# A change to a kernel

A Trainium2 kernel in raw Bass for eight cores. Each change is traced through the code before it is run; then its result is given, and at the end why.

## The inputs

From the reference program:

~~~python
kernel_name = 'mk_sandwich_d2_jaxref_1024_3d51f4'
~~~

The reference program's inputs, by name, type and shape, before any split over the cores:

~~~text
L0_attn_x: float32 [8, 2048, 1024]
L0_attn_W_DQ: float32 [1024, 256]
L0_attn_W_UQ: float32 [256, 1024]
L0_attn_W_QR: float32 [256, 512]
L0_attn_W_DKV: float32 [1024, 256]
L0_attn_W_UK: float32 [256, 1024]
L0_attn_W_UV: float32 [256, 1024]
L0_attn_W_KR: float32 [1024, 32]
L0_attn_W_O: float32 [1024, 1024]
L0_ffn_w1: float32 [4096, 1024]
L0_ffn_b1: float32 [4096]
L0_ffn_w2: float32 [1024, 4096]
L0_ffn_b2: float32 [1024]
L1_attn_mask: int32 [2, 2048]
L1_attn_q_w: float32 [1024, 1024]
L1_attn_q_b: float32 [1024]
L1_attn_k_w: float32 [1024, 1024]
L1_attn_k_b: float32 [1024]
L1_attn_v_w: float32 [1024, 1024]
L1_attn_v_b: float32 [1024]
L1_attn_out_w: float32 [1024, 1024]
L1_attn_out_b: float32 [1024]
L1_ffn_w_up: float32 [4096, 1024]
L1_ffn_w_down: float32 [1024, 4096]
~~~

## The kernel

This version passes the check below. Parts that the changes do not touch are left out, as marked.

~~~python
import math
import numpy as np
import ml_dtypes
import concourse.bass as bass
import concourse.mybir as mybir
from concourse.bass_utils import run_bass_kernel_spmd
F32 = mybir.dt.float32
BF16 = mybir.dt.bfloat16
I8 = mybir.dt.int8
AF = mybir.ActivationFunctionType
ALU = mybir.AluOpType
AX = mybir.AxisListType
S = 2048
D = 1024
NT = 16
NCH = 8
H = 16
DHR = 32
DLAT = 256
DFF = 4096
VW = H * 65
EPS_LN = 1e-5
EPS_RMS = 1e-8
EXP_SCALE = float(1.0 / math.sqrt(96.0))
CL_LO = float(np.float32(np.exp(np.float64(-160.0) / math.sqrt(96.0))))
BF = ml_dtypes.bfloat16
WIDTH = {F32: 4, BF16: 2, I8: 1}
def _rope_tables():
# ... lines 29 to 36 left out
    P = np.zeros((32, 32), dtype=BF)
# ... lines 38 to 41 left out
def _qr_perm():
    perm = []
    for h in range(H):
        perm += [h * 32 + 2 * k for k in range(16)]
        perm += [h * 32 + 2 * k + 1 for k in range(16)]
    return np.array(perm)
def _kr_perm():
    return np.array([2 * k for k in range(16)] + [2 * k + 1 for k in range(16)])
def _mask_tri():
    k = np.arange(128)[:, None]
    q = np.arange(128)[None, :]
    return np.ascontiguousarray((q >= k).astype(BF))
def _pieces(lo, hi, grid=512):
    out = []
    while lo < hi:
        n = min(hi - lo, grid - (lo % grid))
        out.append((lo, n))
        lo += n
    return out
class Region:
    def __init__(self, nc, at, end):
        self.nc, self.at, self.end = nc, at, end
    def take(self, name, parts, cols, dt):
        t = self.nc.alloc_sbuf_tensor_at(name, [parts, cols], dt, offset=self.at)
        self.at += -(-cols * WIDTH[dt] // 32) * 32
        assert self.at <= self.end, (name, self.at, self.end)
        return t
class Kern:
    pass
STATS = ("sum", "ssq", "mean", "var", "m2", "sqv", "rstd", "nmr", "r2")
SEMS = ("c_set c_ld x_ld w0_ld v_ssq0 v_sum0 a_sq0 v_st a_st a_lnx v_xq t_tp v_tp t_pre v_pre v_kr "
# ... lines 73 to 78 left out
def allocate(nc, k):
    base = 16512
    top = nc.sbuf_usable_end
    R = Region(nc, base, top)
# ... lines 83 to 86 left out
    k.ones_b = R.take("c_ones_b", 128, 128, BF16)
# ... lines 88 to 104 left out
    R = Region(nc, free, top)
# ... lines 106 to 124 left out
    R = Region(nc, mid, top)
# ... lines 126 to 136 left out
    R = Region(nc, free, top)
    k.w_ob = R.take("w_ob", 128, 8 * D, BF16)
    k.po = {"po0": [R.take(f"po0_{n}", 128, D, F32) for n in ("o0", "o1", "sq0", "sq1")]}
    for b in range(2):
        R = Region(nc, free, top)
# ... lines 142 to 156 left out
        R = Region(nc, mid, top)
# ... lines 158 to 167 left out
        R = Region(nc, mid + 24 * 2048, top)
# ... lines 169 to 171 left out
    R = Region(nc, free, top)
# ... lines 173 to 179 left out
    k.lnT1 = R.take("lnT1", 128, NCH * S, BF16)
# ... lines 181 to 184 left out
    k.sq1 = [R.take(f"sq1{i}", 128, 512, BF16) for i in range(2)]
    k.mx = R.take("mx", 128, 8, F32)
# ... lines 187 to 198 left out
    R = Region(nc, mid, top)
    k.pbuf1 = [R.take(f"pbuf1{i}", 128, 1024, BF16) for i in range(NP1)]
    k.acc1 = R.take("acc1", 128, 1024, F32)
    k.rden = R.take("rden", 128, 512, F32)
    k.attn1 = R.take("attn1", 128, NCH * S, BF16)
    R = Region(nc, after_alw, top)
# ... lines 205 to 208 left out
    k.psA = nc.alloc_psum_tensor("psA", [128, 2048], F32)
    k.psB = nc.alloc_psum_tensor("psB", [128, 2048], F32)
# ... lines 211 to 241 left out
        heads.append([s[0] for s in steps])
    flat = [it for hd in heads for it in hd]
    return heads, flat
def norm_plan(items):
    N = sum(it.kind == "exp" for it in items)
    M = len(items)
# ... lines 248 to 260 left out
def pv_count(head, block, causal):
    per = 24 if causal else 32
    half = block // 2
    if causal:
        return head * per + (8 if half == 0 else 24)
    return head * per + (16 if half == 0 else 32)
LN_BASE = {"ln0": 0, "lnq": 16, "ln1": 32, "lnd": 48}
def pe_transposes(e, k, tag):
    for t in range(NT):
        pe_transpose(e, k, tag, t)
def pe_transpose(e, k, tag, t):
    b = LN_BASE[tag]
    pt = k.tp_ps[t % 2]
    e.wait_ge(k.s["a_lnx"], b + t + 1)
    if t >= 2:
        e.wait_ge(k.s["v_tp"], b + t - 1)
    for c in range(NCH):
        m = e.transpose(pt[:, c * 128:(c + 1) * 128],
                        k.tp_ln[tag][t % 2][:, c * 128:(c + 1) * 128], k.identB[:])
    m.then_inc(k.s["t_tp"], 1)
def act_ln_apply(e, k, tag, scale, bias):
    b = LN_BASE[tag]
    for t in range(NT):
        if t >= 2:
            e.wait_ge(k.s["t_tp"], b + t - 1)
        e.activation(k.tp_ln[tag][t % 2][:], k.xs[:, t * D:(t + 1) * D], AF.Identity,
                     bias=bias[:, t:t + 1], scale=scale[:, t:t + 1]).then_inc(k.s["a_lnx"], 1)
def dve_tp_evac(e, k, tag, fmT, t, per=NT):
    b = LN_BASE[tag]
    e.wait_ge(k.s["t_tp"], b + t + 1)
    e.tensor_copy(fmT[:].rearrange("p (c k) -> p c k", k=per * 128)[:, :, (t % per) * 128:(t % per + 1) * 128],
                  k.tp_ps[t % 2].rearrange("p (c k) -> p c k", k=128)).then_inc(k.s["v_tp"], 1)
ST_BASE = {"ln0": 0, "lnq": 7, "lnd": 15}
def dve_stats(e, k, tag, nth):
# ... lines 295 to 301 left out
    e.wait_ge(k.s["a_st"], nth + 1)
    e.reciprocal(st["rstd"][:], st["sqv"][:]).then_inc(v, 1)
    e.wait_ge(v, b + 5)
    e.tensor_tensor(st["nmr"][:], st["mean"][:], st["rstd"][:], ALU.mult).then_inc(v, 1)
    e.wait_ge(v, b + 6)
    e.tensor_scalar(st["nmr"][:], st["nmr"][:], -1.0, None, ALU.mult).then_inc(v, 1)
def act_stats(e, k, tag):
    st = k.st[tag]
    e.wait_ge(k.s["v_st"], ST_BASE[tag] + 4)
    e.activation(st["sqv"][:], st["var"][:], AF.Sqrt, bias=k.eps[:]).then_inc(k.s["a_st"], 1)
PO_BASE_V = {"po0": 0, "po1": 176}
PO_BASE_A = {"po0": 0, "po1": 48}
PO_V, PO_A = {"po0": 11, "po1": 11}, {"po0": 3, "po1": 3}
PO_NEXT = {"po0": "lnq", "po1": "lnd"}
def po_taken(k, tag, n):
    return k.s["v_ch"], PO_BASE_V[tag] + (n - 1) * PO_V[tag] + 1
def dve_post(e, k, tag, n, i, psum, bias):
    st, po, v, a = k.st["po"], k.po[tag], k.s["v_ch"], k.s["a_ch"]
    b, ab = PO_BASE_V[tag] + n * PO_V[tag], PO_BASE_A[tag] + n * PO_A[tag]
    o, sq0, sq1 = po[n % 2], po[2], po[3]
# ... lines 322 to 329 left out
    e.wait_ge(v, b)
    e.reduce_sum(st["sum"][:, i:i + 1], o[:], axis=AX.X).then_inc(v, 1)
    e.wait_ge(a, ab + 2)
    e.reduce_sum(st["ssq"][:, i:i + 1], sq0[:], axis=AX.X).then_inc(v, 1)
    e.wait_ge(v, b + 1)
    e.tensor_scalar(st["mean"][:, i:i + 1], st["sum"][:, i:i + 1], 1.0 / D, None, ALU.mult).then_inc(v, 1)
# ... lines 336 to 341 left out
    e.wait_ge(a, ab + 3)
    e.reciprocal(st["rstd"][:, i:i + 1], st["sqv"][:, i:i + 1]).then_inc(v, 1)
    e.wait_ge(v, b + 7)
    e.tensor_scalar(sq1[:], o[:], st["mean"][:, i:i + 1], st["rstd"][:, i:i + 1],
                    ALU.subtract, ALU.mult).then_inc(v, 1)
    e.wait_ge(v, b + 8)
    x = k.xs[:, i * D:(i + 1) * D]
    e.tensor_tensor(x, x, sq1[:], ALU.add).then_inc(v, 1)
    e.wait_ge(v, b + 9)
    e.reduce_sum(k.st[PO_NEXT[tag]]["sum"][:, i:i + 1], x, axis=AX.X).then_inc(v, 1)
def act_post(e, k, tag, n, i):
    st, po, v, a = k.st["po"], k.po[tag], k.s["v_ch"], k.s["a_ch"]
# ... lines 354 to 378 left out
def l0_sync(e, k):
    for dst, src in ((k.identB, "identB"), (k.identF, "identF"), (k.mask0, "mask0"),
                     (k.cos32, "cos32"), (k.sig32, "sig32"), (k.swap32, "swap32")):
        e.dma_start(out=dst[:], in_=k.h[src]).then_inc(k.s["c_ld"], 16)
    e.dma_start(out=k.xs[:].rearrange("p (t d) -> p t d", d=D),
                in_=k.h["x"].rearrange("(t p) d -> p t d", p=128)).then_inc(k.s["x_ld"], 16)
# ... lines 385 to 396 left out
    heads, _ = k.l0
# ... lines 398 to 417 left out
def l0_tensor(e, k):
# ... lines 419 to 436 left out
    for nq in range(4):
# ... lines 438 to 444 left out
    for nq in range(4):
        mm = e.matmul(k.psB[:, nq * 512:(nq + 1) * 512][0:32, :], k.swap32[:],
                      k.krr[:, nq * 512:(nq + 1) * 512], start=True, stop=True)
    mm.then_inc(k.s["t_pre"], 1)
    for kc in range(NT):
# ... lines 450 to 461 left out
    heads, flat = k.l0
    def project(it, h):
        f, base = it.kc, it.slot * 1024
        if it.kind == "sw":
            e.wait_ge(k.s["a_it"], flat[it.i - (3 if f == 0 else 3)].done[1])
        wb, wid, src, rows = {"qc": (k.w_uqb, 64, k.c_qb, 64), "qr": (k.w_qrb, 32, k.c_qb, 32),
                              "kc": (k.w_ukb, 64, k.c_kvb, 64), "sw": (None, 0, None, 32)}[it.kind]
        step = 512 if it.kind == "qr" else D
        for g in range(2):
            nq = f * 2 + g
            out = k.psA[:, base + g * 512: base + (g + 1) * 512][0:rows, :]
            if it.kind == "sw":
                mm = e.matmul(out, k.swap32[:], k.qraw[:, nq * 512:(nq + 1) * 512], start=True, stop=True)
            else:
                for lk in range(2):
                    mm = e.matmul(out, wb[:, lk * step + h * wid: lk * step + (h + 1) * wid],
                                  src[:, lk * S + nq * 512: lk * S + (nq + 1) * 512],
                                  start=(lk == 0), stop=(lk == 1))
        mm.then_inc(k.s["t_it"], 1)
    def slot_free(it):
        if it.i >= 2:
            sem, val = flat[it.i - 2].done
            e.wait_ge(k.s[sem], val)
# ... lines 485 to 488 left out
    for h in range(H):
        items = heads[h + 1]
        N = sum(it.kind == "exp" for it in items)
        M = len(items)
        ticks = norm_plan(items)
        qh, kh = k.qh[h % 2], k.kh[h % 2]
        made = {(x.kind, x.kc): x for x in heads[h]}
        def scores(it):
            slot_free(it)
            if it.kc == 0:
                e.wait_ge(k.s["a_it"], max(made["qc", it.half].done[1], made["kc", 0].done[1]))
                e.wait_ge(k.s[f"d_qr{it.half}"], 16 * (h + 1))
            if it.kc == 8:
                e.wait_ge(k.s["a_it"], made["kc", 1].done[1])
            base = it.slot * 1024
            for lo, nn in _pieces(base + it.q0 - it.half * 1024, base + 1024):
# ... lines 505 to 508 left out
        def pv(it):
            e.wait_ge(k.s["v_p"], it.e + 1)
            if it.kc == 0 and h:
                e.wait_ge(k.s["v_nm"], 4 * (h - 1) + 2 * it.half + 2)
            for gq, nn in _pieces(it.q0, it.q1):
                blk = gq // 512
                lo = it.pslot * 1024 + gq - it.half * 1024
                mm = e.matmul(k.psB[:, gq:gq + nn][0:65, :],
                              k.v0[:, it.kc * VW + h * 65: it.kc * VW + h * 65 + 65],
                              k.pbuf[:, lo:lo + nn],
                              start=(it.kc == 0), stop=(it.kc == min(15, blk * 4 + 3)))
            mm.then_inc(k.s["t_pv"], 1)
        def spread(b):
            e.wait_ge(k.s["v_r"], 4 * h + b + 1)
            e.wait_ge(k.s["a_sc"], 4 * h + b + 1)
            e.matmul(k.psB[0:64, b * 512:(b + 1) * 512], k.ones_f[0:1, 0:64], k.rrow[b % 2][:],
                     start=True, stop=True).then_inc(k.s["t_bc"], 1)
        for n in range(M + 2):
            if n < N:
# ... lines 528 to 543 left out
def l0_vector(e, k):
    e.memset(k.eps[:], EPS_LN).then_inc(k.s["c_set"], 1)
    e.memset(k.ones_f[:], 1.0).then_inc(k.s["c_set"], 1)
    e.memset(k.ones_b[:], 1.0).then_inc(k.s["c_set"], 1)
    e.memset(k.ones_cf[:], 1.0).then_inc(k.s["c_set"], 1)
    e.memset(k.nb80[:], float(-80.0 / math.sqrt(96.0))).then_inc(k.s["c_set"], 1)
    e.memset(k.v0[:].rearrange("p (k c) -> p k c", c=65)[:, :, 64:65], 1.0).then_inc(k.s["c_set"], 1)
    st = k.st["ln0"]
    e.wait_ge(k.s["x_ld"], 16)
    e.reduce_sum(st["sum"][:], k.xs[:].rearrange("p (t d) -> p t d", d=D), axis=AX.X).then_inc(k.s["v_sum0"], 1)
    for t in range(NT):
        e.wait_ge(k.s["a_sq0"], t + 1)
        e.reduce_sum(st["ssq"][:, t:t + 1], k.sq[t % 2][:], axis=AX.X).then_inc(k.s["v_ssq0"], 1)
    e.wait_ge(k.s["v_sum0"], 1)
    e.wait_ge(k.s["v_ssq0"], NT)
# ... lines 559 to 571 left out
    for hf in range(2):
# ... lines 573 to 575 left out
        e.tensor_tensor(k.scr1[:, 0:1024], k.krr[:, c0:c1], k.cos32[:, c0:c1], ALU.mult).then_inc(v, 1)
        e.tensor_tensor(k.kr_b[:, c0:c1], k.psB[:, c0:c1][0:32, :], k.sig32[:, c0:c1], ALU.mult).then_inc(v, 1)
        e.wait_ge(v, 3 * hf + 2)
        e.tensor_tensor(k.kr_b[:, c0:c1], k.scr1[:, 0:1024], k.kr_b[:, c0:c1], ALU.add).then_inc(v, 1)
    e.wait_ge(k.s["c_set"], 6)
    for kc in range(NT):
# ... lines 582 to 586 left out
    for h in range(-1, H):
        items = heads[h + 1]
        N = sum(it.kind == "exp" for it in items)
        M = len(items)
# ... lines 591 to 605 left out
        def rope(it):
# ... lines 607 to 618 left out
            e.tensor_tensor(k.qraw[:, c0:c1], k.scr1[:, 0:1024], k.qraw[:, c0:c1], ALU.add).then_inc(k.s["v_sf"], 2)
        def norm(what, b):
            g = 4 * h + b
            if what == "s1":
                e.wait_ge(k.s["t_pv"], pv_count(h, b, True))
                if g >= 2:
                    e.wait_ge(k.s["t_bc"], g - 1)
                e.reciprocal(k.rrow[b % 2][:], k.psB[64:65, b * 512:(b + 1) * 512]).then_inc(k.s["v_r"], 1)
                return
            e.wait_ge(k.s["t_bc"], g + 1)
            if h % 2 == 0:
                out = k.attn[0:64, (h // 2) * S + b * 512:(h // 2) * S + (b + 1) * 512]
            else:
                if h >= 3 and b == 0:
                    e.wait_ge(k.s["d_as"], 16 * (h // 2))
                out = k.astage[:, b * 512:(b + 1) * 512]
            e.tensor_tensor(out, k.scrA[b % 2][:], k.psB[0:64, b * 512:(b + 1) * 512],
                            ALU.mult).then_inc(k.s["v_nm"], 1)
# ... lines 637 to 650 left out
def l0_scalar(e, k):
# ... lines 652 to 662 left out
    for h in range(-1, H):
        items = heads[h + 1]
        M = len(items)
# ... lines 666 to 686 left out
        def stage(b):
            g = 4 * h + b
            e.wait_ge(k.s["t_pv"], pv_count(h, b, True))
            if g >= 2:
                e.wait_ge(k.s["v_nm"], g - 1)
            e.activation(k.scrA[b % 2][:], k.psB[0:64, b * 512:(b + 1) * 512],
                         AF.Identity).then_inc(k.s["a_sc"], 1)
# ... lines 694 to 704 left out
FF = (dict(tag="lnq", src1="w1t", src2="w2t"), dict(tag="lnd", src1="wupt", src2="wdnt"))
NW, NRAW, AHEAD = 6, 4, 4
TILES = (4, 5, 6, 7, 0, 1, 2, 3)
def ff_used(b, p, i):
    if i < 32:
        return "t_up", (b * 2 + p) * 32 + (i // 2) * 2 + 2
    oh, hp = divmod(i - 32, 16)
    return "t_dn", ((b * 2 + p) * 2 + oh) * 23 + (hp + 1 if hp < 15 else 23)
def ff_slot_loads(b, v):
    first = [64 + (s - 64) % NW for s in range(NW)]
    per = [len(range(f, 128, NW)) for f in first]
    s = v % NW
    return 16 * (b * per[s] + (v - first[s]) // NW + 1)
def ff_slot_stores(b, i):
    s = i % NW
    return 16 * (b * len(range(s, 64, NW)) + i // NW + 1)
def ff_source(k, b, i):
    if i < 32:
        hg, kh = divmod(i, 2)
        return k.h[FF[b]["src1"]][kh * 512:(kh + 1) * 512, hg * 256:(hg + 1) * 256].rearrange(
            "(k p) m -> p k m", p=128)
    oh, hp = divmod(i - 32, 16)
    return k.h[FF[b]["src2"]][hp * 256:(hp + 1) * 256, oh * 512:(oh + 1) * 512].rearrange(
        "(k p) m -> p k m", p=128)
# ... lines 729 to 784 left out
def ff_posts(b, p, x):
    return (p * 8 + x) * 2 if b == 0 else 32 + (p * 8 + x) * 3
# ... lines 787 to 802 left out
def ff_bank(k, tt):
    return k.psA[:, tt * 512:(tt + 1) * 512] if tt < 4 else k.psB[:, (tt - 4) * 512:(tt - 3) * 512]
def ff_pair(k, u):
    return (k.psA[:, 0:1024], k.psA[:, 1024:2048], k.psB[:, 1024:2048])[u % 3]
def ff_taken(k, b, p, oh, tt):
    x = TILES.index(tt)
    return k.s["a_o" if x % 2 == 0 else "v_o"], ((b * 2 + p) * 2 + oh) * 4 + x // 2 + 1
def ff_wait_unit(e, k, b, p, i):
    if p == 0:
        e.wait_ge(k.s["q2"], b * 64 + i + 1)
    else:
        v = 64 + i
        e.wait_ge(k.s[f"wl{v % NW}"], ff_slot_loads(b, v))
def ff_tensor(e, k, b):
# ... lines 817 to 822 left out
    else:
        e.wait_ge(*po_taken(k, "po1", NT))
        for wi in range(2):
# ... lines 826 to 828 left out
            e.matmul(k.psA[:, 0:64][0:1, :], k.ones_cf[:], k.alA[:, wi * 64:(wi + 1) * 64],
                     start=True, stop=True).then_inc(k.s["t_af"], 1)
            e.wait_ge(k.s["v_af"], 5 * wi + 4)
            e.matmul(k.psA[:, 0:1], k.ones_f[0:1, :], k.atot[:, 2 + wi:3 + wi],
                     start=True, stop=True).then_inc(k.s["t_af"], 1)
        e.wait_ge(k.s["v_af"], 10)
    for t in range(8):
# ... lines 836 to 866 left out
    def free(tt):
        if oh:
            e.wait_ge(*ff_taken(k, b, p, 0, tt))
        elif tt in (4, 5):
            if p:
                e.wait_ge(*ff_taken(k, b, p - 1, 1, tt))
            else:
                e.wait_ge(k.s["v_tp"], LN_BASE[FF[b]["tag"]] + NT)
        else:
            e.wait_ge(k.s[evac], b * 64 + p * 32 + {3: 30, 0: 31, 1: 32}[tt // 2])
    def tile(hc, tt):
        w = f.wb[(p * 64 + 32 + oh * 16 + hc // 2) % NW]
        if hc == 0:
            free(tt)
            if b == 0:
                e.matmul(ff_bank(k, tt), k.row0[:], k.B2R[:, oh * 512:(oh + 1) * 512], start=True, stop=False)
        return e.matmul(ff_bank(k, tt), f.hbuf[:, hc * 1024 + tt * 128:hc * 1024 + (tt + 1) * 128],
                        w[:, (hc % 2) * 512:(hc % 2 + 1) * 512], start=(hc == 0 and b == 1), stop=(hc == 31))
# ... lines 885 to 910 left out
def ff_quant1(e, k, b, f, i):
    e.wait_ge(k.s[f"wr{i % NRAW}"], 16 * (b * 16 + i // NRAW + 1))
    if i >= 2:
        e.wait_ge(k.s["q2"], b * 64 + i - 1)
    scale = 64.0 if b == 0 else k.ainv[0 if i < 32 else 1][:]
    e.tensor_scalar(f.wqi[i % 2][:], f.raw[i % NRAW][:], scale, None, ALU.mult).then_inc(k.s["v_q1"], 1)
def ff_quant2_free(e, k, b, i):
    e.wait_ge(k.s["v_q1"], b * 64 + i + 1)
    if i >= NW:
        sem, n = ff_used(b, 0, i - NW)
        e.wait_ge(k.s[sem], n)
        e.wait_ge(k.s[f"ws{i % NW}"], ff_slot_stores(b, i - NW))
def ff_quant2_act(e, k, b, f, i):
    ff_quant2_free(e, k, b, i)
    e.activation(f.wb[i % NW][:], f.wqi[i % 2][:], AF.Identity, scale=1.0 / 64.0).then_inc(k.s["q2"], 1)
def ff_quant2_dve(e, k, b, f, i):
    ff_quant2_free(e, k, b, i)
    e.tensor_scalar(f.wb[i % NW][:], f.wqi[i % 2][:], 1.0, -1.0, ALU.min, ALU.max).then_inc(k.s["q2"], 1)
def ff_half(f, p, oh, tt):
    mem = f.xT[p][:] if oh == 0 else f.hbuf[:, 23 * 1024:31 * 1024]
    return mem.bitcast(F32)[:, tt * 512:(tt + 1) * 512]
def ff_copy_out(e, k, b, f, p, oh, mine):
    for x, tt in enumerate(TILES):
        if x % 2 != mine:
            continue
        e.wait_ge(k.s["t_dn"], ((b * 2 + p) * 2 + oh) * 23 + 16 + x)
        if mine == 0:
            e.activation(ff_half(f, p, oh, tt), ff_bank(k, tt), AF.Identity).then_inc(k.s["a_o"], 1)
        else:
            e.tensor_copy(ff_half(f, p, oh, tt), ff_bank(k, tt)).then_inc(k.s["v_o"], 1)
def ff_half_stats(e, k, b, f, p, oh, x):
    tt = TILES[x]
    e.wait_ge(*ff_taken(k, b, p, oh, tt))
    e.bn_stats(k.bn[:, tt * 12 + oh * 6:tt * 12 + oh * 6 + 6], ff_half(f, p, oh, tt)).then_inc(k.s["v_bn"], 1)
    if oh:
        n = (b * 2 + p) * 16 + 9 + x
        e.wait_ge(k.s["v_bn"], n)
        if p or b:
            e.wait_ge(k.s["g_n"], (b * 2 + p) * 8)
        e.bn_aggr(k.mv[:, 2 * tt:2 * tt + 2], k.bn[:, tt * 12:tt * 12 + 12]).then_inc(k.s["v_ag"], 1)
# ... lines 951 to 966 left out
def ff_normalise(e, k, b, f, p, x):
    tt = TILES[x]
    e.wait_ge(k.s["g_n"], (b * 2 + p) * 8 + x + 1)
    for oh in range(2):
        o = ff_half(f, p, oh, tt)
        if oh == 0:
            e.wait_ge(*ff_taken(k, b, p, 0, tt))
        m = e.activation(o, o, AF.Identity, bias=k.nm[:, tt:tt + 1], scale=k.rs[:, tt:tt + 1])
    m.then_inc(k.s["a_n"], 1)
def ff_vector(e, k, b):
# ... lines 977 to 992 left out
    else:
        v = k.s["v_af"]
        for wi in range(2):
# ... lines 996 to 998 left out
            e.wait_ge(v, m + 1)
            e.reduce_sum(k.atot[:, wi:wi + 1], k.arow[:, wi * 64:(wi + 1) * 64], axis=AX.X).then_inc(v, 1)
            e.wait_ge(v, m + 2)
            e.reciprocal(k.atot[:, 2 + wi:3 + wi], k.atot[:, wi:wi + 1]).then_inc(v, 1)
            e.wait_ge(v, m + 3)
            e.tensor_scalar(k.atot[:, 2 + wi:3 + wi], k.atot[:, 2 + wi:3 + wi], float(D * DFF), None,
# ... lines 1005 to 1011 left out
    def quantise(t):
        if t >= 2:
            e.wait_ge(k.s["a_lnx"], LN_BASE[tag] + t - 1)
        e.tensor_scalar(k.xq_i8[t % 2][:], k.xs[:, t * D:(t + 1) * D], st["mean"][:, t:t + 1],
                        st["r2"][:, t:t + 1], ALU.subtract, ALU.mult).then_inc(k.s["v_xq"], 1)
    def weight(i):
        ff_quant1(e, k, b, f, i)
        if b == 1:
            ff_quant2_dve(e, k, b, f, i)
# ... lines 1021 to 1031 left out
    else:
# ... lines 1033 to 1037 left out
        e.wait_ge(v, sb + 9)
        e.reciprocal(k.small["lnd_scl"][:], k.lnd["sv"][:]).then_inc(v, 1)
        e.wait_ge(v, sb + 10)
        e.tensor_tensor(k.small["lnd_scl"][:], st["rstd"][:], k.small["lnd_scl"][:], ALU.mult).then_inc(v, 1)
# ... lines 1042 to 1049 left out
    for p in range(2):
        for hc in range(32):
            hg = hc // 2
            u = p * 32 + hc
            if p == 0 and hc % 2 == 0:
                weight(hc + AHEAD)
                weight(hc + AHEAD + 1)
                if 1 <= hg < 9 and b == 0:
                    quantise(7 + hg)
                if 3 <= hg < 11:
# ... lines 1060 to 1066 left out
            else:
# ... lines 1068 to 1072 left out
                else:
                    e.wait_ge(k.s["v_acc"], u)
                    e.tensor_tensor(k.acc[:], k.acc[:], k.sqd[u % 2][:], ALU.add).then_inc(k.s["v_acc"], 1)
            if p and 1 <= hc < 9:
                ff_add(e, k, b, f, 0, hc - 1)
        for oh in range(2):
            for hp in range(16):
                i = 32 + oh * 16 + hp + AHEAD
                if p == 0 and i < 64:
                    weight(i)
                if oh and hp < 8:
                    ff_half_stats(e, k, b, f, p, 0, hp)
                if b == 1 and oh and hp == 0:
                    e.wait_ge(k.s["t_rm"], p + 1)
                    if p:
# ... lines 1088 to 1094 left out
def ff_scalar(e, k, b):
# ... lines 1096 to 1106 left out
    def token_tile(t):
        if b == 0:
            e.wait_ge(k.s["v_xq"], t + 1)
        if t >= 2:
            e.wait_ge(k.s["t_tp"], LN_BASE[tag] + t - 1)
        if b == 0:
            e.activation(k.tp_ln[tag][t % 2][:], k.xq_i8[t % 2][:], AF.Identity,
                         scale=1.0 / 16.0).then_inc(k.s["a_lnx"], 1)
        else:
            e.activation(k.tp_ln[tag][t % 2][:], k.xs[:, t * D:(t + 1) * D], AF.Identity,
                         bias=k.small["lnd_nms"][:, t:t + 1], scale=k.small["lnd_scl"][:, t:t + 1]).then_inc(k.s["a_lnx"], 1)
    for t in range(8):
        token_tile(t)
        if b == 0 and t >= 4:
            ff_quant2_act(e, k, b, f, t - 4)
    for p in range(2):
        for hc in range(32):
            hg = hc // 2
            u = p * 32 + hc
            if p == 0 and hc % 2 == 0:
                if b == 0:
                    ff_quant2_act(e, k, b, f, hc + AHEAD)
                    ff_quant2_act(e, k, b, f, hc + AHEAD + 1)
                if 1 <= hg < 9:
                    token_tile(7 + hg)
            if p and hc == 0:
                e.wait_ge(k.s["t_dn"], (b * 2 + 1) * 2 * 23)
            if p and hc == 23:
                e.wait_ge(k.s["v_add"], b * 32 + 16)
            h = f.hbuf[:, hc * 1024:(hc + 1) * 1024]
# ... lines 1137 to 1139 left out
            else:
# ... lines 1141 to 1143 left out
                if u >= 2:
                    e.wait_ge(k.s["v_acc"], u - 1)
                e.activation(k.sqd[u % 2][:], h, AF.Square).then_inc(k.s["a_sq"], 1)
            if p and 1 <= hc < 9:
                ff_normalise(e, k, b, f, 0, hc - 1)
        for oh in range(2):
            for hp in range(16):
                i = 32 + oh * 16 + hp + AHEAD
                if b == 0 and p == 0 and i < 64:
                    ff_quant2_act(e, k, b, f, i)
            ff_copy_out(e, k, b, f, p, oh, 0)
    for x in range(8):
        ff_normalise(e, k, b, f, 1, x)
NP1 = 4
LAG1 = 2
def l1_fill():
    at = [[] for _ in range(64)]
    for m in range(64):
        at[m * 2 // 5 * 2].append((m // 8, m % 8))
    for u in range(8):
        at[53 + u].append((8 + u, None))
    return at
def l1_pv_at():
    at = [[] for _ in range(64 + LAG1 + 1)]
    for i in range(64):
        at[i // 2 * 2 + 3].append(i)
    return at
def l1_sync(e, k):
    e.wait_ge(k.s["v_mx"], NT)
    e.wait_ge(k.s["a_n"], NT)
    e.dma_start(out=k.qb_r[:], in_=k.h["qb"].rearrange("(c p) -> c p", p=128)).then_inc(k.s["l1b_ld"], 16)
    e.dma_start(out=k.kb_r[:], in_=k.h["kb"].rearrange("(c p) -> c p", p=128)).then_inc(k.s["l1b_ld"], 16)
    e.dma_start(out=k.vrow[:], in_=k.h["vb"].rearrange("(o d) -> o d", o=1)).then_inc(k.s["l1b_ld"], 16)
    for i in range(128):
        if i >= 2:
            e.wait_ge(k.s["v_ab"], i - 1)
        if i < 64:
            c, q = divmod(i, 8)
            src = k.h["wupt"][c * 128:(c + 1) * 128, q * 512:(q + 1) * 512]
        else:
            c, q = divmod(i - 64, 2)
            src = k.h["wdnt"][c * 128:(c + 1) * 128, q * 512:(q + 1) * 512]
        e.dma_start(out=k.alw[i % 2][:], in_=src).then_inc(k.s[f"al{i % 2}"], 16)
    e.wait_ge(k.s["v_at"], 32)
    e.dma_start(out=k.orow[:], in_=k.h["ob"].rearrange("(o d) -> o d", o=1)).then_inc(k.s["ob_ld"], 16)
def l1_gpsimd(e, k):
# ... lines 1190 to 1192 left out
    var = k.mvx[:].rearrange("p (t two) -> p t two", two=2)[:, :, 1]
    g, vv, rstd, nmr = k.s["g_l1"], k.small["ln1_vv"], k.small["ln1_rstd"], k.small["ln1_nmr"]
    e.tensor_scalar(vv[:], var, EPS_LN, None, ALU.add).then_inc(g, 1)
    e.wait_ge(g, 1)
    e.tensor_tensor(rstd[:], vv[:], k.nhalf[:], ALU.pow).then_inc(g, 1)
    e.wait_ge(g, 2)
    e.tensor_tensor(nmr[:], mean, rstd[:], ALU.mult).then_inc(g, 1)
    e.wait_ge(g, 3)
    e.tensor_scalar(nmr[:], nmr[:], -1.0, None, ALU.mult).then_inc(g, 1)
    e.memset(k.ones64[:], 1.0).then_inc(k.s["g_one"], 1)
    e.memset(k.half[:], 0.5).then_inc(k.s["g_one"], 1)
    e.wait_ge(k.s["g_one"], 2)
    for j in range(9):
        if j < 8:
            if j:
                e.wait_ge(k.s["t_f"], 16 * (j - 1) + 8)
            for w, src in ((k.qwb, "qwt"), (k.kwb, "kwt")):
                e.dma_start(out=w[:].rearrange("p (k m) -> p k m", m=128),
                            in_=k.h[src][:, j * 128:(j + 1) * 128].rearrange("(k p) m -> p k m", p=128)
                            ).then_inc(k.s["w_q"], 16)
            if j == 0:
                e.dma_start(out=k.vwT[:].rearrange("p (k m) -> p k m", m=D),
                            in_=k.h["vwt"].rearrange("(k p) m -> p k m", p=128)).then_inc(k.s["w_v"], 16)
        if j >= 1:
            if j >= 3:
                e.wait_ge(k.s["a_e"], 64 * (j - 2))
            e.wait_ge(k.s["v_m2"], j)
            e.tensor_tensor(k.root[:], k.mm2[:, 2:3], k.half[:], ALU.pow).then_inc(k.s["g_rt"], 1)
            e.wait_ge(k.s["g_rt"], j)
            e.tensor_scalar(k.negb[(j - 1) % 2][:], k.root[:], -1.0, None, ALU.mult).then_inc(k.s["g_nb"], 1)
    e.wait_ge(k.s["t_pv1"], 64 * 8)
    e.wait_ge(k.s["v_at"], 32)
    e.dma_start(out=k.owT[:].rearrange("p (k m) -> p k m", m=D),
                in_=k.h["owt"].rearrange("(k p) m -> p k m", p=128)).then_inc(k.s["w_lo"], 16)
def l1_unit(k, j, u):
    lo = 1024 + (u % 2) * 512
    return k.psB[:, lo:lo + 512]
def l1_tensor(e, k):
    for n, raw in enumerate((k.qb_r, k.kb_r)):
        e.wait_ge(k.s["v_l1"], 1 + n)
        e.wait_ge(k.s["l1b_ld"], 48)
        e.transpose(k.psA[:, 0:8], raw[:], k.identF[0:8, 0:8]).then_inc(k.s["t_l1"], 1)
    e.wait_ge(k.s["v_l1"], 3)
    pe_transposes(e, k, "ln1")
    e.wait_ge(k.s["v_tp"], LN_BASE["ln1"] + NT)
    for n2 in range(2):
        e.wait_ge(k.s["v_l1"], 3 + n2)
        e.matmul(k.psB[:, 0:512], k.ones_f[0:1, :], k.vrow[:, n2 * 512:(n2 + 1) * 512],
                 start=True, stop=True).then_inc(k.s["t_l1"], 1)
    def project(j, u, dc):
        if dc == 0:
            if u == 0:
                e.wait_ge(k.s["w_q"], 32 * (j + 1))
            if 16 * j + u >= 2:
                e.wait_ge(k.s["v_f"], 16 * j + u - 1)
        w, nq = (k.qwb, k.kwb)[u // 4], u % 4
        mm = e.matmul(l1_unit(k, j, u), w[:, dc * 128:(dc + 1) * 128],
                      k.lnT1[:, dc * S + nq * 512: dc * S + (nq + 1) * 512],
                      start=(dc == 0), stop=(dc == 7))
        if dc == 7:
            mm.then_inc(k.s["t_f"], 1)
    def bound(j, u):
        e.wait_ge(k.s["v_f"], 16 * j + u - 1)
        e.wait_ge(k.s["v_sq"], 8 * j + u - 7)
        e.matmul(l1_unit(k, j, u), k.ones_b[:], k.sq1[u % 2][:], start=True, stop=True).then_inc(k.s["t_f"], 1)
    for u in range(8):
        for dc in range(NCH):
            project(0, u, dc)
    e.wait_ge(k.s["w_v"], 16)
    for kc in range(NT):
        if kc >= 2:
            e.wait_ge(k.s["v_lv"], kc - 1)
        lo = (kc % 2) * 1024
        for dc in range(NCH):
            for n2 in range(2):
                mm = e.matmul(k.psA[:, lo + n2 * 512: lo + (n2 + 1) * 512],
                              k.lnT1[:, dc * S + kc * 128: dc * S + (kc + 1) * 128],
                              k.vwT[:, dc * D + n2 * 512: dc * D + (n2 + 1) * 512],
                              start=(dc == 0), stop=(dc == 7))
        mm.then_inc(k.s["t_lv"], 1)
        if 1 <= kc <= 8:
            bound(0, 7 + kc)
    e.wait_ge(k.s["v_lv"], NT)
    e.wait_ge(k.s["v_l1"], 5)
    e.wait_ge(k.s["g_one"], 2)
    fill, pv_at = l1_fill(), l1_pv_at()
    def scores(j, i):
        n, b, kc = 64 * j + i, i // 16, i % 16
        qp, kp = k.qp[j % 2], k.kp[j % 2]
        if i == 0:
            e.wait_ge(k.s["v_f"], 16 * j + 8)
        if n >= 2:
            e.wait_ge(k.s["a_e"], n - 1)
        for hh in range(2):
            r = hh * 64
            mm = e.matmul(k.psA[:, (n % 2) * 1024 + hh * 512: (n % 2) * 1024 + (hh + 1) * 512],
                          kp[r:r + 64, kc * 128:(kc + 1) * 128], qp[r:r + 64, b * 512:(b + 1) * 512],
                          start=True, stop=True)
        mm.then_inc(k.s["t_s"], 1)
    def product(j, i):
        n, b, kc = 64 * j + i, i // 16, i % 16
        e.wait_ge(k.s["a_e"], n + 1)
        if kc == 0 and n:
            e.wait_ge(k.s["v_cp"], 4 * j + b)
        p = k.pbuf1[n % NP1]
        for hh in range(2):
            e.matmul(k.psB[hh * 64:(hh + 1) * 64, 0:512],
                     k.v1[:, kc * D + j * 128 + hh * 64: kc * D + j * 128 + (hh + 1) * 64],
                     p[:, hh * 512:(hh + 1) * 512], start=(kc == 0), stop=(kc == 15))
        for hh in range(2):
            mm = e.matmul(k.psB[hh * 64:(hh + 1) * 64, 512:1024], k.ones64[:],
                          p[:, hh * 512:(hh + 1) * 512], start=(kc == 0), stop=(kc == 15))
        mm.then_inc(k.s["t_pv1"], 1)
    for j in range(8):
        for i in range(64):
            scores(j, i)
            if j < 7:
                for u, dc in fill[i]:
                    if dc is None:
                        bound(j + 1, u)
                    else:
                        project(j + 1, u, dc)
            if j and i <= LAG1:
                for x in pv_at[64 + i]:
                    product(j - 1, x)
            for x in pv_at[i]:
                product(j, x)
    for i in range(LAG1 + 1):
        for x in pv_at[64 + i]:
            product(7, x)
    e.wait_ge(k.s["v_at"], 32)
    e.wait_ge(k.s["w_lo"], 16)
    e.wait_ge(k.s["ob_ld"], 16)
    for n2 in range(2):
        if n2:
            e.wait_ge(k.s["v_l1"], 6)
        e.matmul(k.psB[:, 0:512], k.ones_f[0:1, :], k.orow[:, n2 * 512:(n2 + 1) * 512],
                 start=True, stop=True).then_inc(k.s["t_l1"], 1)
    pe_oproj(e, k, "po1", k.attn1, k.owT)
def l1_vector(e, k):
    v = k.s["v_l1"]
    e.wait_ge(k.s["l1b_ld"], 48)
    e.tensor_scalar(k.qb_r[:], k.qb_r[:], 0.125, None, ALU.mult).then_inc(v, 1)
    e.wait_ge(k.s["t_l1"], 1)
    e.tensor_copy(k.qb8[:], k.psA[:, 0:8]).then_inc(v, 1)
    e.wait_ge(k.s["t_l1"], 2)
    e.tensor_copy(k.kbp[:], k.psA[:, 0:8]).then_inc(v, 1)
    for t in range(NT):
        dve_tp_evac(e, k, "ln1", k.lnT1, t)
    for n2 in range(2):
        e.wait_ge(k.s["t_l1"], 3 + n2)
        e.tensor_copy(k.VBC[:, n2 * 512:(n2 + 1) * 512], k.psB[:, 0:512]).then_inc(v, 1)
    e.wait_ge(v, 5)
    def project(j, u):
        q, nq = u < 4, u % 4
        dst = (k.qp if q else k.kp)[j % 2]
        if u == 0 and j >= 2:
            e.wait_ge(k.s["t_s"], 64 * (j - 1))
        e.wait_ge(k.s["t_f"], 16 * j + u + 1)
        e.tensor_scalar(dst[:, nq * 512:(nq + 1) * 512], l1_unit(k, j, u), 0.125 if q else 1.0,
                        (k.qb8 if q else k.kbp)[:, j:j + 1], ALU.mult, ALU.add).then_inc(k.s["v_f"], 1)
    def square(j, x):
        src = (k.qp if x < 4 else k.kp)[j % 2]
        m = 8 * j + x
        if m >= 2:
            e.wait_ge(k.s["t_f"], 16 * j + 8 + x - 1 if x >= 2 else 16 * (j - 1) + 15 + x)
        e.wait_ge(k.s["v_f"], 16 * j + x + 1)
        a = src[:, (x % 4) * 512:(x % 4 + 1) * 512]
        e.tensor_tensor(k.sq1[x % 2][:], a, a, ALU.mult).then_inc(k.s["v_sq"], 1)
    def largest(j, x):
        e.wait_ge(k.s["t_f"], 16 * j + 8 + x + 1)
        e.reduce_max(k.mx[:, x:x + 1], l1_unit(k, j, x), axis=AX.X).then_inc(k.s["v_f"], 1)
        if x == 7:
            if j:
                e.wait_ge(k.s["g_nb"], j)
            vm = k.s["v_mm"]
            e.wait_ge(k.s["v_f"], 16 * j + 16)
            e.reduce_max(k.mm2[:, 0:1], k.mx[:, 0:4], axis=AX.X).then_inc(vm, 1)
            e.reduce_max(k.mm2[:, 1:2], k.mx[:, 4:8], axis=AX.X).then_inc(vm, 1)
            e.wait_ge(vm, 2 * j + 2)
            e.tensor_tensor(k.mm2[:, 2:3], k.mm2[:, 0:1], k.mm2[:, 1:2], ALU.mult).then_inc(k.s["v_m2"], 1)
    for u in range(8):
        project(0, u)
    for kc in range(NT):
        if kc < 8:
            square(0, kc)
        e.wait_ge(k.s["t_lv"], kc + 1)
        e.tensor_tensor(k.v1[:, kc * D:(kc + 1) * D], k.psA[:, (kc % 2) * 1024:(kc % 2 + 1) * 1024],
                        k.VBC[:], ALU.add).then_inc(k.s["v_lv"], 1)
        if 1 <= kc <= 8:
            largest(0, kc - 1)
    def norm(g):
        j, b = g // 4, g % 4
        e.wait_ge(k.s["t_pv1"], 16 * (g + 1))
        if g:
            e.wait_ge(k.s["v_at"], g)
        e.tensor_copy(k.acc1[:], k.psB[:, 0:1024]).then_inc(k.s["v_cp"], 1)
        e.wait_ge(k.s["v_cp"], g + 1)
        e.reciprocal(k.rden[:], k.acc1[:, 512:1024]).then_inc(k.s["v_rc"], 1)
        e.wait_ge(k.s["v_rc"], g + 1)
        e.tensor_tensor(k.attn1[:, j * S + b * 512: j * S + (b + 1) * 512], k.acc1[:, 0:512], k.rden[:],
                        ALU.mult).then_inc(k.s["v_at"], 1)
    def piece(i):
        e.wait_ge(k.s[f"al{i % 2}"], 16 * (i // 2 + 1))
        e.reduce_sum(k.alA[:, i:i + 1], k.alw[i % 2][:], axis=AX.X,
                     apply_absolute_value=True).then_inc(k.s["v_ab"], 1)
    fill, pv_at = l1_fill(), l1_pv_at()
    for j in range(8):
        for i in range(64):
            if j < 7:
                for u, dc in fill[i]:
                    if dc == 7:
                        project(j + 1, u)
                    elif dc is None:
                        largest(j + 1, u - 8)
                if 51 <= i < 59:
                    square(j + 1, i - 51)
            if j and i <= LAG1:
                for x in pv_at[64 + i]:
                    if x % 16 == 15:
                        norm(4 * (j - 1) + x // 16)
            for x in pv_at[i]:
                if x % 16 == 15:
                    norm(4 * j + x // 16)
            if i % 4 == 3:
                piece(16 * j + i // 4)
    norm(31)
    e.wait_ge(k.s["t_l1"], 5)
    e.tensor_copy(k.OBC[:, 0:512], k.psB[:, 0:512]).then_inc(v, 1)
    e.wait_ge(k.s["t_l1"], 6)
    e.tensor_copy(k.OBC[:, 512:1024], k.psB[:, 0:512]).then_inc(v, 1)
    e.wait_ge(v, 7)
    for i in range(NT):
        e.wait_ge(k.s["t_o"], NT + i + 1)
        dve_post(e, k, "po1", i, i, k.psA[:, (i % 2) * 1024:(i % 2 + 1) * 1024], k.OBC)
def l1_scalar(e, k):
    e.wait_ge(k.s["g_l1"], 4)
    act_ln_apply(e, k, "ln1", k.small["ln1_rstd"], k.small["ln1_nmr"])
    e.wait_ge(k.s["v_lv"], NT)
    for n in range(64 * 8):
        j = n // 64
        if n % 64 == 0:
            e.wait_ge(k.s["g_nb"], j + 1)
        e.wait_ge(k.s["t_s"], n + 1)
        if n >= NP1:
            e.wait_ge(k.s["t_pv1"], n - NP1 + 1)
        e.activation(k.pbuf1[n % NP1][:], k.psA[:, (n % 2) * 1024:(n % 2 + 1) * 1024], AF.Exp,
                     scale=1.0, bias=k.negb[j % 2][:]).then_inc(k.s["a_e"], 1)
    for i in range(NT):
        act_post(e, k, "po1", i, i)
def sync_program(e, k):
    l0_sync(e, k)
    ff_sync(e, k, 0)
    l1_sync(e, k)
    ff_sync(e, k, 1)
    for n in range(NT):
        t = n // 8 * 8 + TILES[n % 8]
        e.wait_ge(k.s["v_add"], 32 + 2 * n + 2)
        e.dma_start(out=k.out[t * 128:(t + 1) * 128, :], in_=k.xs[:, t * D:(t + 1) * D]).then_inc(k.s["st_x"], 16)
    e.wait_ge(k.s["st_x"], 16 * NT)
def gpsimd_program(e, k):
    l0_gpsimd(e, k)
    ff_gpsimd(e, k, 0)
    l1_gpsimd(e, k)
    ff_gpsimd(e, k, 1)
    e.wait_ge(k.s["st_x"], 16 * NT)
def tensor_program(e, k):
    l0_tensor(e, k)
    ff_tensor(e, k, 0)
    l1_tensor(e, k)
    ff_tensor(e, k, 1)
def vector_program(e, k):
    l0_vector(e, k)
    e.wait_ge(k.s["a_ch"], PO_BASE_A["po0"] + NT * PO_A["po0"])
    ff_vector(e, k, 0)
    e.wait_ge(k.s["a_n"], NT)
    l1_vector(e, k)
    e.wait_ge(k.s["a_ch"], PO_BASE_A["po1"] + NT * PO_A["po1"])
    ff_vector(e, k, 1)
def scalar_program(e, k):
    l0_scalar(e, k)
    ff_scalar(e, k, 0)
    l1_scalar(e, k)
    ff_scalar(e, k, 1)
def build():
# ... lines 1478 to 1481 left out
    for n, shp in (("x", [S, D]), ("w_dq", [D, DLAT]), ("w_uq", [DLAT, D]),
# ... lines 1483 to 1490 left out
        k.h[n] = nc.dram_tensor(n, shp, F32, kind="ExternalInput").ap()
    for n, shp in (("identB", [128, 128]), ("cos32", [32, S]), ("sig32", [32, S]),
                   ("swap32", [32, 32]), ("mask0", [128, 128])):
        k.h[n] = nc.dram_tensor(n, shp, BF16, kind="ExternalInput").ap()
    k.out = nc.dram_tensor("xout", [S, D], F32, kind="ExternalOutput").ap()
    k.ffn = [None, None]
    allocate(nc, k)
    for b in range(2):
        k.ffn[b].wq = nc.dram_tensor(f"wq{b}_scr", [64, 128, 1024], BF16, kind="Internal").ap()
    psB = k.psB
    k.s = {n: nc.alloc_semaphore(n) for n in SEMS}
    k.l0 = l0_plan()
    k.tp_ps = [psB[:, i * 512:(i + 1) * 512].bitcast(BF16) for i in range(2)]
    with nc.Block() as block:
        block.sync(lambda e: sync_program(e, k))
# ... lines 1506 to 1510 left out
_BUILD_CACHE = {}
def _get(builder, name):
    if name not in _BUILD_CACHE:
        _BUILD_CACHE[name] = builder()
    return _BUILD_CACHE[name]
def kernel(**inputs):
    f32 = lambda a: np.ascontiguousarray(np.asarray(a, dtype=np.float32))
    x = f32(inputs["L0_attn_x"])
    _ = inputs.get("L1_attn_mask")
# ... lines 1520 to 1545 left out
    res = run_bass_kernel_spmd(nc, in_maps, core_ids=list(range(8)))
    out = np.stack([r["xout"] for r in res.results], axis=0)
    return np.ascontiguousarray(out.astype(np.float32))
~~~

## The check

Each version is built for the chip and then run in the instruction-level simulator with its race detector on. The run must end, and the outputs must be finite and agree with the reference within bounds. A version can fail by a data race, a semaphore race, a deadlock, NaN or inf, wrong values, a read of memory that it has not written, or a refusal by the build. The simulator fills memory that was never written with NaN and refuses most reads of bytes that still belong to an earlier tile.

## Change 1, to the kernel above

~~~diff
--- before.py
+++ after.py
@@ -1156,17 +1156,31 @@
         ff_normalise(e, k, b, f, 1, x)
 NP1 = 4
 LAG1 = 2
+ORDER = (0, 1, 2, 3, 4, 8, 9, 5, 10, 11, 6, 12, 7, 13, 14, 15)
+PLACE = {u: x for x, u in enumerate(ORDER)}
 def l1_fill():
+    parts = []
+    for u in ORDER:
+        parts += [(u, c) for c in range(8)] if u < 8 else [(u, None)]
     at = [[] for _ in range(64)]
-    for m in range(64):
-        at[m * 2 // 5 * 2].append((m // 8, m % 8))
-    for u in range(8):
-        at[53 + u].append((8 + u, None))
+    for i in range(64):
+        n = {2: 3, 3: 0, 9: 2}.get(i % 16, 1)
+        for _ in range(n):
+            if parts and (parts[0][0] < 13 or i >= 57 + parts[0][0] - 13):
+                at[i].append(parts.pop(0))
+    assert not parts
+    return at
+def l1_squares():
+    at = [[] for _ in range(64)]
+    for i, x in enumerate(l1_fill()):
+        for u, c in x:
+            if c is None:
+                at[i - 5].append(u - 8)
     return at
 def l1_pv_at():
     at = [[] for _ in range(64 + LAG1 + 1)]
     for i in range(64):
-        at[i // 2 * 2 + 3].append(i)
+        at[i + LAG1 + (1 if i % 16 == 0 else 0)].append(i)
     return at
 def l1_sync(e, k):
     e.wait_ge(k.s["v_mx"], NT)
@@ -1205,7 +1219,7 @@
     for j in range(9):
         if j < 8:
             if j:
-                e.wait_ge(k.s["t_f"], 16 * (j - 1) + 8)
+                e.wait_ge(k.s["t_f"], 16 * (j - 1) + PLACE[7] + 1)
             for w, src in ((k.qwb, "qwt"), (k.kwb, "kwt")):
                 e.dma_start(out=w[:].rearrange("p (k m) -> p k m", m=128),
                             in_=k.h[src][:, j * 128:(j + 1) * 128].rearrange("(k p) m -> p k m", p=128)
@@ -1225,7 +1239,7 @@
     e.dma_start(out=k.owT[:].rearrange("p (k m) -> p k m", m=D),
                 in_=k.h["owt"].rearrange("(k p) m -> p k m", p=128)).then_inc(k.s["w_lo"], 16)
 def l1_unit(k, j, u):
-    lo = 1024 + (u % 2) * 512
+    lo = 1024 + (PLACE[u] % 2) * 512
     return k.psB[:, lo:lo + 512]
 def l1_tensor(e, k):
     for n, raw in enumerate((k.qb_r, k.kb_r)):
@@ -1239,23 +1253,31 @@
         e.wait_ge(k.s["v_l1"], 3 + n2)
         e.matmul(k.psB[:, 0:512], k.ones_f[0:1, :], k.vrow[:, n2 * 512:(n2 + 1) * 512],
                  start=True, stop=True).then_inc(k.s["t_l1"], 1)
+    def bank_free(j, u):
+        n = 16 * j + PLACE[u]
+        if n >= 2:
+            e.wait_ge(k.s["v_f"], n - 1)
     def project(j, u, dc):
         if dc == 0:
             if u == 0:
                 e.wait_ge(k.s["w_q"], 32 * (j + 1))
-            if 16 * j + u >= 2:
-                e.wait_ge(k.s["v_f"], 16 * j + u - 1)
+            bank_free(j, u)
         w, nq = (k.qwb, k.kwb)[u // 4], u % 4
-        mm = e.matmul(l1_unit(k, j, u), w[:, dc * 128:(dc + 1) * 128],
-                      k.lnT1[:, dc * S + nq * 512: dc * S + (nq + 1) * 512],
-                      start=(dc == 0), stop=(dc == 7))
+        for hh in range(2):
+            mm = e.matmul(l1_unit(k, j, u)[hh * 64:(hh + 1) * 64, :],
+                          w[:, dc * 128 + hh * 64: dc * 128 + (hh + 1) * 64],
+                          k.lnT1[:, dc * S + nq * 512: dc * S + (nq + 1) * 512],
+                          start=(dc == 0), stop=(dc == 7))
         if dc == 7:
             mm.then_inc(k.s["t_f"], 1)
     def bound(j, u):
-        e.wait_ge(k.s["v_f"], 16 * j + u - 1)
+        bank_free(j, u)
         e.wait_ge(k.s["v_sq"], 8 * j + u - 7)
-        e.matmul(l1_unit(k, j, u), k.ones_b[:], k.sq1[u % 2][:], start=True, stop=True).then_inc(k.s["t_f"], 1)
-    for u in range(8):
+        for hh in range(2):
+            mm = e.matmul(l1_unit(k, j, u)[hh * 64:(hh + 1) * 64, :], k.ones_b[:, 0:64], k.sq1[u % 2][:],
+                          start=True, stop=True)
+        mm.then_inc(k.s["t_f"], 1)
+    for u in ORDER[:5]:
         for dc in range(NCH):
             project(0, u, dc)
     e.wait_ge(k.s["w_v"], 16)
@@ -1270,8 +1292,13 @@
                               k.vwT[:, dc * D + n2 * 512: dc * D + (n2 + 1) * 512],
                               start=(dc == 0), stop=(dc == 7))
         mm.then_inc(k.s["t_lv"], 1)
-        if 1 <= kc <= 8:
-            bound(0, 7 + kc)
+        if 1 <= kc <= 11:
+            u = ORDER[4 + kc]
+            if u >= 8:
+                bound(0, u)
+            else:
+                for dc in range(NCH):
+                    project(0, u, dc)
     e.wait_ge(k.s["v_lv"], NT)
     e.wait_ge(k.s["v_l1"], 5)
     e.wait_ge(k.s["g_one"], 2)
@@ -1348,20 +1375,21 @@
         dst = (k.qp if q else k.kp)[j % 2]
         if u == 0 and j >= 2:
             e.wait_ge(k.s["t_s"], 64 * (j - 1))
-        e.wait_ge(k.s["t_f"], 16 * j + u + 1)
+        e.wait_ge(k.s["t_f"], 16 * j + PLACE[u] + 1)
         e.tensor_scalar(dst[:, nq * 512:(nq + 1) * 512], l1_unit(k, j, u), 0.125 if q else 1.0,
                         (k.qb8 if q else k.kbp)[:, j:j + 1], ALU.mult, ALU.add).then_inc(k.s["v_f"], 1)
     def square(j, x):
         src = (k.qp if x < 4 else k.kp)[j % 2]
-        m = 8 * j + x
-        if m >= 2:
-            e.wait_ge(k.s["t_f"], 16 * j + 8 + x - 1 if x >= 2 else 16 * (j - 1) + 15 + x)
-        e.wait_ge(k.s["v_f"], 16 * j + x + 1)
+        if x >= 2:
+            e.wait_ge(k.s["t_f"], 16 * j + PLACE[6 + x] + 1)
+        elif j:
+            e.wait_ge(k.s["t_f"], 16 * (j - 1) + PLACE[14 + x] + 1)
+        e.wait_ge(k.s["v_f"], 16 * j + PLACE[x] + 1)
         a = src[:, (x % 4) * 512:(x % 4 + 1) * 512]
         e.tensor_tensor(k.sq1[x % 2][:], a, a, ALU.mult).then_inc(k.s["v_sq"], 1)
     def largest(j, x):
-        e.wait_ge(k.s["t_f"], 16 * j + 8 + x + 1)
-        e.reduce_max(k.mx[:, x:x + 1], l1_unit(k, j, x), axis=AX.X).then_inc(k.s["v_f"], 1)
+        e.wait_ge(k.s["t_f"], 16 * j + PLACE[8 + x] + 1)
+        e.reduce_max(k.mx[:, x:x + 1], l1_unit(k, j, 8 + x), axis=AX.X).then_inc(k.s["v_f"], 1)
         if x == 7:
             if j:
                 e.wait_ge(k.s["g_nb"], j)
@@ -1371,52 +1399,63 @@
             e.reduce_max(k.mm2[:, 1:2], k.mx[:, 4:8], axis=AX.X).then_inc(vm, 1)
             e.wait_ge(vm, 2 * j + 2)
             e.tensor_tensor(k.mm2[:, 2:3], k.mm2[:, 0:1], k.mm2[:, 1:2], ALU.mult).then_inc(k.s["v_m2"], 1)
-    for u in range(8):
+    for u in ORDER[:5]:
         project(0, u)
     for kc in range(NT):
-        if kc < 8:
-            square(0, kc)
+        if kc + 1 <= 11 and ORDER[5 + kc] >= 8:
+            square(0, ORDER[5 + kc] - 8)
         e.wait_ge(k.s["t_lv"], kc + 1)
         e.tensor_tensor(k.v1[:, kc * D:(kc + 1) * D], k.psA[:, (kc % 2) * 1024:(kc % 2 + 1) * 1024],
                         k.VBC[:], ALU.add).then_inc(k.s["v_lv"], 1)
-        if 1 <= kc <= 8:
-            largest(0, kc - 1)
-    def norm(g):
+        if 1 <= kc <= 11:
+            u = ORDER[4 + kc]
+            if u >= 8:
+                largest(0, u - 8)
+            else:
+                project(0, u)
+    def norm(g, part):
         j, b = g // 4, g % 4
-        e.wait_ge(k.s["t_pv1"], 16 * (g + 1))
-        if g:
-            e.wait_ge(k.s["v_at"], g)
-        e.tensor_copy(k.acc1[:], k.psB[:, 0:1024]).then_inc(k.s["v_cp"], 1)
-        e.wait_ge(k.s["v_cp"], g + 1)
-        e.reciprocal(k.rden[:], k.acc1[:, 512:1024]).then_inc(k.s["v_rc"], 1)
-        e.wait_ge(k.s["v_rc"], g + 1)
-        e.tensor_tensor(k.attn1[:, j * S + b * 512: j * S + (b + 1) * 512], k.acc1[:, 0:512], k.rden[:],
-                        ALU.mult).then_inc(k.s["v_at"], 1)
+        if part == 0:
+            e.wait_ge(k.s["t_pv1"], 16 * (g + 1))
+            if g:
+                e.wait_ge(k.s["v_at"], g)
+            e.tensor_copy(k.acc1[:], k.psB[:, 0:1024]).then_inc(k.s["v_cp"], 1)
+        elif part <= 4:
+            e.wait_ge(k.s["v_cp"], g + 1)
+            c = (part - 1) * 128
+            e.reciprocal(k.rden[:, c:c + 128], k.acc1[:, 512 + c:640 + c]).then_inc(k.s["v_rc"], 1)
+        else:
+            e.wait_ge(k.s["v_rc"], 4 * g + 4)
+            e.tensor_tensor(k.attn1[:, j * S + b * 512: j * S + (b + 1) * 512], k.acc1[:, 0:512], k.rden[:],
+                            ALU.mult).then_inc(k.s["v_at"], 1)
     def piece(i):
         e.wait_ge(k.s[f"al{i % 2}"], 16 * (i // 2 + 1))
         e.reduce_sum(k.alA[:, i:i + 1], k.alw[i % 2][:], axis=AX.X,
                      apply_absolute_value=True).then_inc(k.s["v_ab"], 1)
-    fill, pv_at = l1_fill(), l1_pv_at()
+    fill, pv_at, sq_at = l1_fill(), l1_pv_at(), l1_squares()
+    todo = []
     for j in range(8):
         for i in range(64):
+            ended = [4 * (j - 1) + x // 16 for x in pv_at[64 + i] if x % 16 == 15] if j and i <= LAG1 else []
+            ended += [4 * j + x // 16 for x in pv_at[i] if x % 16 == 15]
+            for g in ended:
+                norm(g, 0)
+                todo += [(g, part) for part in range(1, 6)]
             if j < 7:
                 for u, dc in fill[i]:
                     if dc == 7:
                         project(j + 1, u)
                     elif dc is None:
                         largest(j + 1, u - 8)
-                if 51 <= i < 59:
-                    square(j + 1, i - 51)
-            if j and i <= LAG1:
-                for x in pv_at[64 + i]:
-                    if x % 16 == 15:
-                        norm(4 * (j - 1) + x // 16)
-            for x in pv_at[i]:
-                if x % 16 == 15:
-                    norm(4 * j + x // 16)
+                for x in sq_at[i]:
+                    square(j + 1, x)
+            if todo and not ended:
+                norm(*todo.pop(0))
             if i % 4 == 3:
                 piece(16 * j + i // 4)
-    norm(31)
+    norm(31, 0)
+    for part in range(1, 6):
+        norm(31, part)
     e.wait_ge(k.s["t_l1"], 5)
     e.tensor_copy(k.OBC[:, 0:512], k.psB[:, 0:512]).then_inc(v, 1)
     e.wait_ge(k.s["t_l1"], 6)
~~~

### Trace

1. The diff, hunk by hunk.
- `ORDER`, `PLACE`: a new order for the 16 units of a round (8 projections, 8 bounds).
- `l1_fill`: a new table of the iteration at which each part runs. `l1_squares`: new table, a square 5 iterations before its bound. `l1_pv_at`: products at lag 2, or 3 when `i % 16 == 0`.
- `l1_gpsimd`: the `t_f` threshold before `qwb`/`kwb` are reloaded.
- `l1_unit`: the psB bank (2 or 3) follows `PLACE[u] % 2`.
- `l1_tensor`: `bank_free`; `project` and `bound` write two 64-partition halves; the prologue interleaves units with the v1 loop.
- `l1_vector`: thresholds on `t_f`, `v_f`; the prologue; `norm` split in six parts through `todo`; `square` issued from `sq_at`.

2. The order in numbers. `PLACE` is 0:0, 1:1, 2:2, 3:3, 4:4, 8:5, 9:6, 5:7, 10:8, 11:9, 6:10, 12:11, 7:12, 13:13, 14:14, 15:15. The parts list has 72 entries: units 0-4 at 0-39, 8 at 40, 9 at 41, unit 5 at 42-49, 10 at 50, 11 at 51, unit 6 at 52-59, 12 at 60, unit 7 at 61-68, then 13, 14, 15 at 69, 70, 71.

3. `l1_fill` by hand. A block of 16 iterations pops 3+0+2+13 = 18 parts, so 54 are gone after i=47. The running totals in the last block are 48:55, 49:56, 50:59, 51:59, 52:60, 53:61, 54:62, 55:63, 56:64, 57:66, 58:67, 59:68, 60:69, 61:70, 62:71, 63:72. The gate `i >= 57 + parts[0][0] - 13` asks only 57, 58, 59 for units 13, 14, 15, so it never holds anything back. `assert not parts` passes with 72. Unit 7's `dc == 7` part is index 68, so it lands at i=60. Bounds 13, 14, 15 land at 61, 62, 63.

4. Earlier positions: unit 0 ends at i=6, unit 2 at 20, unit 4 and bound 8 at 34, bound 9 at 36, unit 5 at 43, bounds 10 and 11 at 44 and 45, unit 6 at 52, bound 12 at 53.

5. Banks and `bank_free`. Place n uses bank n%2 and waits for `v_f >= n-1`, meaning the evacuation of place n-2 is done. VectorE evacuates in the same order (`project` at `dc == 7`, `largest` at `dc is None`), so the count names the right unit. `largest` now passes `8 + x` to `l1_unit`, which matches the PE's `l1_unit(k, j, u)`.

6. Are the half writes legal? `l1_unit(...)[hh * 64:(hh + 1) * 64, :]` with 64 stationary columns is the form `product` already uses. The Trainium skill's PSUM page says a `first_mm` clears bits only in the quadrants it writes, so the `hh=1` start leaves the `hh=0` sum alone. `ones_b[:, 0:64]` still gives every one of the 64 rows the full column sum. Sound.

7. Weight reload: `16 * (j - 1) + PLACE[7] + 1` = 13 in round 0. Place 12 is the last projection, and all of 0-7 come at or before it. The reload is ordered after the last read of `qwb` and `kwb`.

8. Round 0 prologue. Units 0-4 come first; then at kc=1..11 come units 8, 9, 5, 10, 11, 6, 12, 7, 13, 14, 15. VectorE issues square 0 at kc=0, square 1 at 1, 2 at 3, 3 at 4, 4 at 6, 5 at 8, 6 at 9, 7 at 10. Square 7 waits for `v_f >= 13`, which `project(0, 7)` at kc=8 supplies, and for `t_f >= 14`, which bound 13 on the PE at kc=9 supplies. Bound 13 needs `v_f >= 12` and `v_sq >= 6`; square 5 ran at kc=8. The prologue goes through.

9. Does the old `scores` wait still cover all of kp? `e.wait_ge(k.s["v_f"], 16 * j + 8)` now covers places 0-7, which leaves out units 6 and 7. Key chunks kc >= 8 are first read at i=8, and that `scores` waits for `a_e >= 64j+7`. Those exponentials wait for `g_nb >= j+1`, which follows `v_m2`, which follows `v_f >= 16j+16`. The chain orders the read after the evacuation.

10. Products and `norm`. `at[3]` receives 0 then 1, x=15 is at 17, x=16 at 19. `norm(0, 0)` copies at i=17, and product 16 waits for `v_cp >= 1`. Parts 1-5 run at i=18..22; each reciprocal increments `v_rc`, 4 per group, which fits `4 * g + 4`. The next copy waits for `v_at >= g`, so `acc1` and `rden` are not overwritten early. x=63 falls at index 65 of a 67-entry list.

11. Squares in the main loop. `at[i - 5].append(u - 8)` with bounds at 34, 36, 44, 45, 53, 61, 62, 63 puts squares 0-7 at i=29, 31, 39, 40, 48, 56, 57, 58.
- Square 0 at 29 needs unit 0 (i=6): closes.
- Square 2 at 39 needs bound 8 on the PE (i=34) and unit 2: closes.
- Square 4 at 48 needs bound 10 (i=44) and unit 4: closes.
- Square 5 at 56 needs bound 11 (i=45) and unit 5 (i=43): closes.
- Square 6 at 57 needs bound 12 (i=53) and unit 6 (i=52): closes.

12. Square 7 at i=58. Is its input made before then? The wait is `e.wait_ge(k.s["v_f"], 16 * j + PLACE[x] + 1)`, so `16j+13` for the round being prepared. Its thirteenth increment comes from `project(j + 1, u)` with u=7, which VectorE itself issues at i=60, where `fill[i]` holds (7, 7). At i=58 `fill` holds only index 66, which is (7, 5), and triggers nothing. VectorE has by then issued places 0-11, so `v_f` stands at 16j+12.

13. Can anything else raise `v_f`? Its printed increments are in `project` and `largest`, both on VectorE, and `SEMS` and other functions partly unseen have no part in this count, since the passing thresholds number exactly 16 per round. VectorE's queue is in order, so the wait at i=58 stands in front of the instruction at i=60 that would satisfy it. The preceding `t_f` wait, `16 * j + PLACE[13] + 1` = 16j+14, belongs to a bound the PE issues at i=61; passing or not, it does not help.

14. When is it met? The outer j=0 already prepares round 1 (`if j < 7`), so at j=0, i=58 the wait is `v_f >= 29` while 28 is all that has been issued. The old code put squares at 51..58 with unit 7 finished by i=50, so this dependence was satisfied there. VectorE stops; bound 15 on the PE waits for `v_sq >= 16` and stops as well; `v_m2` for round 1 is never raised, so GpSimd and the exponentials of round 1 stop.

15. Weighing. The printed lines before that point showed no unordered access: banks, `sq1` slots, `acc1`, and the weight reload are all covered. The self-wait of VectorE in square 7 is certain on every schedule and depends only on printed tables. The forecast is a hang in the first round of the second layer's attention loop.

Verdict before the run: it deadlocks (chance of passing: 3 in 100).

### Result

The version deadlocked.

~~~text
DeadlockException: Deadlock detected!
simulate(): machine quiescent with 5 timeline(s) still parked — deadlock:
  Core 0: DVE waits for an instruction of its own.
  Core 0: DVE is stuck at I-20200 (EventSemaphore, just before kernel.py:1389): v_f (Sem177) is 28 and must be >= 29. DVE I-20205 (TensorScalarPtr, kernel.py:1379) would add 1, but comes 5 instructions after this wait, on the same engine; 99 more instructions would add to it.
  Core 0: SP is stuck at I-613 (EventSemaphore, just before kernel.py:1200): v_ab (Sem184) is 14 and must be >= 15. DVE I-20203 (TensorReduce, kernel.py:1433) would add 1, but comes 3 instructions after I-20200, where DVE is stuck; 113 more instructions would add to it.
  Core 0: ACT is stuck at I-24950 (EventSemaphore, just before kernel.py:1478): t_s (Sem170) is 63 and must be >= 64. PE I-9361 (Matmult, kernel.py:1315) would add 1, but comes 11 instructions after I-9350, where PE is stuck; 448 more instructions would add to it.
  Core 0: PL is stuck at I-1578 (EventSemaphore, just before kernel.py:1234): v_m2 (Sem180) is 1 and must be >= 2. DVE I-20217 (TensorTensor, kernel.py:1401) would add 1, but comes 17 instructions after I-20200, where DVE is stuck; 6 more instructions would add to it.
  Core 0: PE is stuck at I-9350 (EventSemaphore, just before kernel.py:1277): v_f (Sem177) is 28 and must be >= 29. DVE I-20205 (TensorScalarPtr, kernel.py:1379) would add 1, but comes 5 instructions after I-20200, where DVE is stuck; 99 more instructions would add to it.
~~~

## Trying a fix

Step 12 found this: DVE's wait at line 1389 for v_f 29 is square 7 at i=58, and line 1379, five instructions later, is `project` of unit 7 at i=60. The square must follow that evacuation. Bound 15 runs at 63, so a lead of three, not five, supplies this.

~~~diff
--- before.py
+++ after.py
@@ -1176,5 +1176,5 @@
         for u, c in x:
             if c is None:
-                at[i - 5].append(u - 8)
+                at[i - 3].append(u - 8)
     return at
 def l1_pv_at():
~~~

Squares move to i=31, 33, 41, 42, 50, 58, 59, 60. At 60 `fill` is handled before `sq_at`, so v_f 29 is already issued. Its other wait, t_f 30, is bound 13 on PE at 61, which needs only v_f 28 and v_sq 14, the latter from square 5 at 58. Every square still precedes its bound. The remaining risk is a race in the split `norm` or in later rounds, which the hang hid; none shows in the printed waits. Chance of passing: 88 in 100.

The patched version passed the check.

The run confirms that square 7 at i=60, after `project` of unit 7, lets the kernel finish with valid outputs and no race; the patched version was not run on a chip. The fault is cured: the wait is unchanged and its increment now comes first. Every square gives up two iterations of lead, though only square 7 needed a move. Finishing unit 7 earlier in `l1_fill` is another place to mend.

## Why change 1 failed

An in-order queue cannot pass a wait whose missing increment stands behind it on the same queue. The order is in the code's tables, and the Trainium skill gives VectorE strict FIFO. A chip would hang too (not run). Before the change unit 7 was evacuated by i=50 and the squares began at i=51, so each square's input was already made.

The trace in hindsight. The forecast was right. Steps 11 to 13 decided it. The message names no iterations, but it gives the two counts and shows the increment behind the wait on the same queue, as these steps predict.

One claim of step 14 on the aftermath does not hold, and another is imprecise. "bound 15 on the PE waits for `v_sq >= 16` and stops as well": PE never gets there; it stops at bound 14, i=62, on `v_f` 28 against 29. "the exponentials of round 1 stop": they do not run, but ACT never reaches their wait for `g_nb`; it already stops in round 0, at n=63, with `t_s` 63 against 64.

Step 13 left open the `t_f` wait of 30. The result settles it: VectorE is past it, since bound 13 on PE comes before the stop there. Step 15 found no unordered access in the lines before that point; the passing run of the patched version reported none either, in any round.

To carry over. When work is rescheduled by fixed iteration offsets on an in-order engine queue, take each wait that moved, or whose increment moved. Where only that same engine can supply the increment, compute the iteration at which it issues it, and check that it comes earlier in the queue, in particular for the last units of a round.
